# A change to a kernel

A Trainium2 kernel in Tile for eight cores. Each change is traced through the code before it is run; then its result is given, and at the end why.

## The inputs

From the reference program:

~~~python
kernel_name = 'mk_macaron_d1_jaxref_r8_e6e42c'
~~~

The reference program's inputs, by name, type and shape, before any split over the cores:

~~~text
L0_attn_x: bfloat16 [32, 256, 128]
L0_attn_norm_w: bfloat16 [128]
L0_attn_in_proj_w: bfloat16 [512, 128]
L0_attn_conv_w: bfloat16 [256, 1, 4]
L0_attn_conv_b: bfloat16 [256]
L0_attn_x_proj_w: bfloat16 [160, 256]
L0_attn_dt_proj_w: bfloat16 [256, 128]
L0_attn_dt_proj_b: bfloat16 [256]
L0_attn_A_log: bfloat16 [256, 16]
L0_attn_D_param: bfloat16 [256]
L0_attn_out_proj_w: bfloat16 [128, 256]
L0_ffn_Wg: bfloat16 [128, 8]
L0_ffn_bg: bfloat16 [8]
L0_ffn_W1: bfloat16 [8, 128, 128]
L0_ffn_b1: bfloat16 [8, 128]
L0_ffn_W2: bfloat16 [8, 128, 128]
L0_ffn_b2: bfloat16 [8, 128]
~~~

## The kernel

This version passes the check below.

~~~python
import heapq
from concourse import mybir
import concourse.bass as bass
from concourse.masks import make_identity
AF = mybir.ActivationFunctionType
OP = mybir.AluOpType
AX = mybir.AxisListType
BF = mybir.dt.bfloat16
F32 = mybir.dt.float32
ET = mybir.EngineType
H = 128
NS = 4
T = 256
E = 8
N = 16
BIG = 1.0e30
CORES = 8
DTT = BF
def input_shard_spec():
    return {"L0_attn_x": (("core_a", "core_b", "hbm"), None, None)}
def kernel(tc, ins, outs):
    with tc.sbuf_pool(name="const", bufs=1) as cp, tc.sbuf_pool(name="work", bufs=2) as wp, \
            tc.psum_pool(name="pmm", bufs=3) as pmm, tc.psum_pool(name="py", bufs=1) as py:
        with tc.manual_schedule(engines={ET.Activation, ET.PE, ET.DVE, ET.Pool}):
            Kern(tc, ins, outs, cp, wp, pmm, py).build()
class Kern:
    def __init__(self, tc, ins, outs, cp, wp, pmm, py):
        self.tc, self.nc, self.ins, self.out = tc, tc.nc, ins, outs[0]
        self.cp, self.wp, self.pmm, self.py = cp, wp, pmm, py
        self.last, self.keep = {}, []
    def c(self, shape, dt=BF, name="t"):
        return self.cp.tile(list(shape), dt, name=name)
    def w(self, shape, dt=BF, name="t", bufs=None):
        return self.wp.tile(list(shape), dt, name=name, tag=name, **({} if bufs is None else {"bufs": bufs}))
    def pm(self, shape, dt=F32, name="mm"):
        return self.pmm.tile(list(shape), dt, name=name, tag="mm")
    def after(self, ins, prev):
        if prev is not None:
            self.tc.add_manual_dep(ins.ins, prev.ins.name, mybir.DependencyInfo(
                mybir.DependencyClass.NoSync, mybir.DependencyReason.DATA), reason="order")
    def group(self, tile, mms, first=True, last=True):
        prev = self.last.get(id(tile))
        for i, (o, l, r) in enumerate(mms):
            ins = self.nc.tensor.matmul(o, l, r, start=(first and i == 0), stop=(last and i == len(mms) - 1))
            self.after(ins, prev)
            prev = ins
        self.last[id(tile)] = prev
        self.keep.append(tile)
        return prev
    def evac(self, eng, o, i):
        if eng == "act":
            return self.nc.scalar.copy(o, i)
        return self.nc.vector.tensor_copy(o, i)
    def load(self):
        nc, ins, c = self.nc, self.ins, self.c
        dma = nc.sync.dma_start
        self.x0 = c([128, 8, H], BF, "x0")
        xin = ins["L0_attn_x"].rearrange("s (p j) h -> p s (j h)", j=2)
        x0v = self.x0[:].rearrange("p (s j) h -> p s (j h)", s=NS)
        self.wg = c([128, E], BF, "wg")
        self.bg = c([128, E], BF, "bg")
        self.b2 = c([128, H], BF, "b2")
        b1 = c([E, H], BF, "b1")
        al = c([128, 2, N], BF, "al")
        self.w1 = c([128, E, H], BF, "w1")
        self.w2 = c([128, E, H], BF, "w2")
        cw, inw, nw = c([128, 2, 128, 4], BF, "cw"), c([128, 4, H], BF, "inw"), c([128, 1], BF, "nw")
        xpw, xpw2 = c([128, 2 * 128], BF, "xpw"), c([32, 2 * 128], BF, "xpw2")
        dtw, vec, ow = c([128, 2, 128], BF, "dtw"), c([128, 3, 2], BF, "vec"), c([128, 2 * 128], BF, "ow")
        nc.vector.memset(self.bg[:], 0.0)
        nc.vector.memset(self.b2[:], 0.0)
        dma(out=x0v[:, 0], in_=xin[:, 0])
        dma(out=x0v[:, 1], in_=xin[:, 1])
        dma(out=self.wg[:], in_=ins["L0_ffn_Wg"][:, :])
        dma(out=self.bg[0:1, :], in_=ins["L0_ffn_bg"][:][None, :])
        dma(out=x0v[:, 2:4], in_=xin[:, 2:4])
        dma(out=b1[:], in_=ins["L0_ffn_b1"][:, :])
        dma(out=al[:], in_=ins["L0_attn_A_log"].rearrange("(a p) n -> p a n", p=128))
        dma(out=self.w1[:], in_=ins["L0_ffn_W1"].rearrange("e h i -> h e i"))
        dma(out=cw[:].rearrange("p a d k -> p (a d k)"),
            in_=ins["L0_attn_conv_w"].rearrange("d o k -> (d o k)").partition_broadcast(128))
        dma(out=inw[:], in_=ins["L0_attn_in_proj_w"].rearrange("(a p) h -> p a h", p=128))
        dma(out=self.w2[:], in_=ins["L0_ffn_W2"].rearrange("e i h -> i e h"))
        dma(out=self.b2[0:E, :], in_=ins["L0_ffn_b2"][:, :])
        dma(out=nw[:], in_=ins["L0_attn_norm_w"][:][:, None])
        dma(out=xpw[:], in_=ins["L0_attn_x_proj_w"][0:128, :])
        dma(out=dtw[:], in_=ins["L0_attn_dt_proj_w"].rearrange("(a p) r -> p a r", p=128))
        dma(out=xpw2[:], in_=ins["L0_attn_x_proj_w"][128:160, :])
        for i, k in enumerate(["L0_attn_conv_b", "L0_attn_dt_proj_b", "L0_attn_D_param"]):
            dma(out=vec[:, i], in_=ins[k].rearrange("(a p) -> p a", p=128))
        dma(out=ow[:], in_=ins["L0_attn_out_proj_w"][:, :])
        self.raw = dict(b1=b1, inw=inw, cw=cw, nw=nw, vec=vec, xpw=xpw, xpw2=xpw2, dtw=dtw, al=al, ow=ow)
    def prep_ffn(self):
        nc, c, raw = self.nc, self.c, self.raw
        V = nc.vector
        self.idb = c([128, 128], BF, "idb")
        make_identity(nc, self.idb[:])
        self.warm = c([128, 128], BF, "warm")
        V.memset(self.warm[:].bitcast(F32), 0.0)
        self.mhalf = c([128, 16], F32, "mhalf")
        V.memset(self.mhalf[:], -0.5)
        self.ones = c([128, 128], BF, "ones")
        V.memset(self.ones[:].bitcast(F32), 0.0)
        V.memset(self.ones[0:1, :], 1.0)
        self.rev = c([128, E], F32, "rev")
        for e in range(E):
            V.memset(self.rev[:, e:e + 1], float(E - e))
        self.oh = [c([128, 4, 128], BF, "oh%d" % i) for i in range(2)]
        for o in self.oh:
            V.memset(o[:].rearrange("p g t -> p (g t)").bitcast(F32), 0.0)
        self.ohi = 0
        self.wbc = c([128, 2, 144], BF, "wbc")
        V.memset(self.wbc[:].rearrange("p a m -> p (a m)").bitcast(F32), 0.0)
        self.gb = c([128, E, H], BF, "gb")
        V.memset(self.gb[:].rearrange("p e h -> p (e h)").bitcast(F32), 0.0)
        self.idx = self.w([128, 128, N], BF, "cb", bufs=3)
        ea = c([128, 2, N], F32, "ea")
        self.A = c([128, 2, N], F32, "A")
        scr = c([128, 1], F32, "scr")
        nc.scalar.activation(scr[:], self.mhalf[:, 0:1], AF.Exp)
        nc.scalar.copy(self.idx[:], self.idb[:, :, None].to_broadcast([128, 128, N]))
        nc.scalar.activation(ea[:], raw["al"][:], AF.Exp)
        self.ea = ea
        nc.scalar.activation(scr[:], self.mhalf[:, 0:1], AF.Gelu)
    def prep_pool(self):
        nc, c, raw = self.nc, self.c, self.raw
        G = nc.gpsimd
        zero = self.w([128, 128, N], BF, "dg", bufs=4)
        G.memset(zero[:].rearrange("p t n -> p (t n)").bitcast(F32), 0.0)
        for g in (2, 3, 0, 1):
            nc.sync.dma_start(out=self.dgd[g], in_=zero[:])
        yield self.t(("G", 0.9))
        yield "r1"
        nc.gpsimd.affine_select(self.gb[0:E], raw["b1"][:, None, :].to_broadcast([E, E, H]), pattern=[[-1, E], [0, H]],
                                base=0, channel_multiplier=1, compare_op=OP.is_equal, fill=-BIG)
        self.set("gb")
        yield self.t(("G", 1.5))
        yield "xh4"
        self.nwf = c([128, 1], F32, "nwf")
        G.tensor_copy(self.nwf[:], raw["nw"][:])
        self.set("nw")
        G.tensor_scalar(self.A[:], self.ea[:], -1.0, 0.0, OP.mult, OP.add)
        self.set("A")
        vecf = c([128, 3, 2], F32, "vecf")
        G.tensor_copy(vecf[:], raw["vec"][:])
        self.convb, self.dtb, dpar = vecf[:, 0], vecf[:, 1], vecf[:, 2]
        self.set("vec")
        yield self.t(("G", 0.5))
        for s0 in (0, 2):
            G.memset(self.dA[s0][:].rearrange("p a s n t -> p (a s n) t")[:, :, 0:1], 0.0)
        yield self.t(("G", 0.56))
        self.dD = c([128, 2, 128], BF, "dD")
        for a in range(2):
            G.tensor_scalar(self.dD[:, a], self.idb[:], dpar[:, a:a + 1], 1.0, OP.mult, OP.mult)
        yield self.t(("G", 0.7))
        self.set("dD")
    def prep_mamba(self):
        nc, c, raw = self.nc, self.c, self.raw
        V = nc.vector
        yield "nw"
        yield "gelu0"
        inwT = c([128, 4, 128], BF, "inwT")
        self.wkT = c([128, 2, 4, 128], BF, "wkT")
        self.wzT = inwT[:, 2:4]
        p = self.pm([128, 4, 128], BF)
        for a in range(4):
            nc.tensor.transpose(p[:, a], raw["inw"][:, a], self.idb[:])
        yield self.t(("P", 0.3))
        V.tensor_scalar(inwT[:], p[:], self.nwf[:], None, OP.mult)
        yield self.t(("D", 0.4))
        for a in range(2):
            V.tensor_tensor(self.wkT[:, a], inwT[:, a, None, :].to_broadcast([128, 4, 128]),
                            raw["cw"][:, a].rearrange("p d k -> p k d"), OP.mult)
            yield self.t(("D", 0.6))
        self.set("wkT")
        p = self.pm([128, 2, 128], BF)
        for a in range(2):
            nc.tensor.transpose(p[:, a], raw["dtw"][:, a], self.idb[:])
        yield self.t(("P", 0.16))
        dtwT = c([128, 256], BF, "dtwT")
        yield "gelu1"
        nc.scalar.copy(dtwT[:], p[:].rearrange("p a b -> p (a b)"))
        yield self.t(("A", 0.3))
        self.wdt = c([128, 2, 256], BF, "wdt")
        p = self.pm([128, 2, 256], F32)
        for a in range(2):
            self.group(p, [(p[:, a], raw["xpw"][:, a * 128:(a + 1) * 128], dtwT[:])])
        yield self.t(("P", 0.27))
        V.tensor_copy(self.wdt[:], p[:])
        yield self.t(("D", 0.6))
        p = self.pm([128, 2, 32], BF)
        for a in range(2):
            nc.tensor.transpose(p[:, a], raw["xpw2"][:, a * 128:(a + 1) * 128], self.idb[0:32, 0:32])
        yield self.t(("P", 0.16))
        V.tensor_copy(self.wbc[:, :, 0:32], p[:])
        self.set("wx")
        yield "silu0"
        self.owT = c([128, 2, 128], BF, "owT")
        p = self.pm([128, 2, 128], BF)
        for a in range(2):
            nc.tensor.transpose(p[:, a], raw["ow"][:, a * 128:(a + 1) * 128], self.idb[:])
        yield self.t(("P", 0.16))
        V.tensor_copy(self.owT[:], p[:])
        self.set("owT")
    def stats(self, src, ng, two):
        nc = self.nc
        st = self.w([128, ng, 6], F32, "st")
        mv = self.w([128, ng, 2], F32, "mv", bufs=4)
        for g in range(ng):
            nc.vector.bn_stats(st[:, g], src[:, g])
        for g in range(ng):
            nc.vector.bn_aggr(mv[:, g], st[:, g])
        k = 2 if two else 1
        ve = self.w([128, k, ng], F32, "ve%d" % k)
        nc.vector.tensor_scalar(ve[:, 0], mv[:, :, 1], 1e-5, None, OP.add)
        if two:
            nc.vector.tensor_scalar(ve[:, 1], mv[:, :, 1], 1.0 + 1e-6, 1e-11, OP.mult, OP.add)
        yield self.t(("D", 0.31 * ng + (0.3 if two else 0.2)))
        r = self.w([128, k, ng], F32, "r%d" % k, bufs=4)
        nc.gpsimd.tensor_tensor(r[:].rearrange("p a b -> p (a b)"), ve[:].rearrange("p a b -> p (a b)"),
                                self.mhalf[:, 0:k * ng], OP.pow)
        end = self.t(("G", 0.35 + 0.165 * k * ng))
        if "scan" not in self.flags:
            yield end
        return mv, r
    def norm(self, src, mv, r, ng, eng):
        nc = self.nc
        xh = self.w([128, ng, H], BF, "xh")
        if eng == "dve":
            for g in range(ng):
                nc.vector.tensor_scalar(xh[:, g], src[:, g], mv[:, g, 0:1], r[:, g:g + 1], OP.subtract, OP.mult)
            yield self.t(("D", 0.22 * ng))
        else:
            nb = self.w([128, ng], F32, "nb")
            nc.gpsimd.tensor_tensor(nb[:], mv[:, :, 0], r, OP.mult)
            nc.gpsimd.tensor_scalar(nb[:], nb[:], -1.0, 0.0, OP.mult, OP.add)
            if eng == "act":
                yield self.t(("G", 0.4)) + self.margin()
                for g in range(ng):
                    nc.scalar.activation(xh[:, g], src[:, g], AF.Identity, bias=nb[:, g:g + 1], scale=r[:, g:g + 1])
                yield self.t(("A", 0.39 * ng))
            else:
                for g in range(ng):
                    nc.gpsimd.tensor_scalar(xh[:, g], src[:, g], r[:, g:g + 1], nb[:, g:g + 1], OP.mult, OP.add)
                yield self.t(("G", 0.42 * ng)) + self.margin()
        return xh
    def front(self, f, src, ng, eng, ev):
        nc, V = self.nc, self.nc.vector
        mv, r = yield from self.stats(src, ng, False)
        if "r" in f:
            self.set(f["r"])
        xh = yield from self.norm(src, mv, r[:, 0], ng, eng)
        if "xh" in f:
            self.set(f["xh"])
        if "tr" in f:
            yield f["tr"]
        p = self.pm([128, ng, 128], BF)
        for g in range(ng):
            nc.tensor.transpose(p[:, g], xh[:, g], self.idb[:])
        yield self.t(("P", 0.07 * ng))
        f["xhT"] = xhT = self.w([128, ng, 128], BF, "xhT", bufs=3)
        self.evac(ev, xhT[:], p[:])
        yield self.ev(ev, ng)
        lg = self.pm([128, ng, E])
        for g in range(ng):
            self.group(lg, [(lg[:, g], xhT[:, g], self.wg[:]), (lg[:, g], self.ones[:], self.bg[:])])
        yield self.t(("P", 0.1))
        if "early" in f:
            self.set("early")
            f["hps"] = hps = [self.pdb.tile([128, 4, T], F32, name="db") for _ in range(2)]
            for e in range(0, E, 2):
                self.group(hps[e // 4], [(hps[e // 4][:, (e + i) % 4], self.w1[:, e + i], xhT[:].rearrange("p g t -> p (g t)"))
                                         for i in range(2)], True, False)
            self.t(("P", 1.05))
        mx = self.w([128, ng], F32, "mx")
        key = self.w([128, ng, E], F32, "key")
        key2 = self.w([128, ng, E], F32, "key2")
        km = self.w([128, ng], F32, "km")
        oh = self.oh[self.ohi % 2]
        self.ohi += 1
        steps = [lambda: V.tensor_reduce(mx[:], lg[:], AX.X, OP.max),
                 lambda: V.tensor_tensor(key[:], lg[:], mx[:, :, None].to_broadcast([128, ng, E]), OP.is_ge),
                 lambda: V.tensor_tensor(key2[:], key[:], self.rev[:, None, :].to_broadcast([128, ng, E]), OP.mult),
                 lambda: V.tensor_reduce(km[:], key2[:], AX.X, OP.max),
                 lambda: V.tensor_tensor(oh[:, 0:ng, 0:E], key2[:], km[:, :, None].to_broadcast([128, ng, E]), OP.is_equal)]
        for n, st in enumerate(steps):
            st()
            if n == 4 or "scan" not in self.flags:
                yield self.t(("D", 0.09))
            else:
                self.t(("D", 0.22))
        p = self.pm([128, ng, 128], BF)
        for g in range(ng):
            nc.tensor.transpose(p[:, g], oh[:, g], self.idb[:])
        yield self.t(("P", 0.07 * ng))
        f["ohT"] = ohT = self.w([128, ng, 128], BF, "ohT", bufs=3)
        self.evac(ev, ohT[:], p[:])
        yield self.ev(ev, ng)
    def back(self, f, src, ng, dst, big=False, done=None, hold=None, split=False):
        nc = self.nc
        xhT, ohT = f["xhT"], f["ohT"]
        yield "gb"
        xf = xhT[:].rearrange("p g t -> p (g t)")
        of = ohT[:].rearrange("p g t -> p (g t)")
        per = 512 // (ng * 128)
        hts, ends = [], []
        if split:
            ypt = [self.py.tile([128, T], F32, name="yp") if g else self.pm([128, T]) for g in range(ng)]
            yps = [t[:, 0:H] for t in ypt]
        elif not hold:
            yp = self.pm([128, ng, H])
        ymm = lambda g, e: (yp[:, g], hts[e // per][:, e % per, g * 128:(g + 1) * 128], self.w2[:, e])
        fed = 0
        for e0 in range(0, E, per):
            if "hps" in f:
                hp2 = f["hps"][e0 // 4]
                hp = hp2[:, e0 % 4:e0 % 4 + 2]
                for e in (e0, e0 + 2) if e0 % 4 == 0 else ():
                    self.group(hp2, [(hp2[:, (e + i) % 4], self.gb[:, e + i], of) for i in range(2)], False, True)
            elif big:
                hp2 = self.phead.tile([128, per, ng * 128], F32, name="hp")
                hp = hp2[:]
            else:
                hp2 = self.pm([128, per, ng * 128])
                hp = hp2[:]
            for i in range(per if "hps" not in f else 0):
                self.group(hp2, [(hp[:, i], self.w1[:, e0 + i], xf), (hp[:, i], self.gb[:, e0 + i], of)])
            hT = self.w([128, per, ng * 128], BF, "hT", bufs=8)
            hts.append(hT)
            nc.scalar.activation(hT[:], hp, AF.Gelu)
            ends.append(self.t(("P", 0.26 if "hps" in f else 0.52), ("A", 0.48)) + self.now)
            if "hps" in f:
                continue
            yield max(0.3, self.free["P"] - self.now, ends[-2] + 0.2 - self.now if len(ends) > 1 and not big else 0.0)
            if e0 >= 2 * per and not hold:
                mm = [ymm(0, e) for e in range(fed, fed + per)]
                if fed == 0:
                    mm = [(yp[:, 0], ohT[:, 0], self.b2[:])] + mm
                self.group(yp, mm, fed == 0, False)
                self.t(("P", 0.07 * len(mm)))
                fed += per
        if done:
            self.set(done)
        if not split:
            yield max(0.0, ends[-1] - self.now)
        if split:
            for e0 in range(fed, E, per):
                for g in range(ng):
                    self.group(ypt[g], ([(yps[g], ohT[:, g], self.b2[:])] if e0 == 0 else []) +
                               [(yps[g], hts[e // per][:, e % per, g * 128:(g + 1) * 128], self.w2[:, e])
                                for e in range(e0, e0 + per)], e0 == 0, e0 + per == E)
            yield self.t(("P", 0.3))
        if hold:
            yield hold
            yp = self.pm([128, ng, H])
        if not split:
            if hold:
                for g in range(ng):
                    mm = [(yp[:, g], ohT[:, g], self.b2[:])] + [ymm(g, e) for e in range(E)]
                    for i in (0, 5):
                        self.group(yp, mm[i:i + 5], i == 0, i == 5)
                        self.t(("P", 0.32))
                        yield 0.6
            else:
              self.group(yp, ([] if fed else [(yp[:, 0], ohT[:, 0], self.b2[:])]) + [ymm(0, e) for e in range(fed, E)],
                       fed == 0, True)
            for g in range(1, 1 if hold else ng):
                if big:
                    self.t(("P", 0.3 if g == 1 else 0.6))
                else:
                    yield self.t(("P", 0.3 if g == 1 else 0.6))
                self.group(yp, [(yp[:, g], ohT[:, g], self.b2[:])] + [ymm(g, e) for e in range(E)])
            yield self.t(("P", 0.6))
        if done:
            self.set("y" + done[-1])
        dst = dst if isinstance(dst, list) else [(0, ng, dst)]
        for g0, n, d in dst:
            eng = nc.vector
            if split:
                for g in range(g0, g0 + n):
                    eng.scalar_tensor_tensor(d[:, g - g0], yps[g], 0.5, src[:, g], OP.mult, OP.add)
            else:
                eng.scalar_tensor_tensor(d, yp[:, g0:g0 + n], 0.5, src[:, g0:g0 + n], OP.mult, OP.add)
        end = self.t(("D", 0.1 + 0.13 * ng))
        if not hold:
            yield end
    def pre(self, ch, s0, q, ns, eng, ev, dgdma, gates, big=False):
        nc, V = self.nc, self.nc.vector
        ng = ns * 2
        w = ns * 0.12
        src = self.x1[:, (s0 + q) * 2:(s0 + q) * 2 + ng]
        mv, r = yield from self.stats(src, ng, True)
        xnT = self.w([128, ns, T + 3], BF, "xnT")
        nc.gpsimd.memset(xnT[:, :, 0:3], 0.0)
        xh = yield from self.norm(src, mv, r[:, 1], ng, eng)
        p = self.pm([128, ng, 128], BF)
        for g in range(ng):
            nc.tensor.transpose(p[:, g], xh[:, g], self.idb[:])
        yield self.t(("P", 0.07 * ng))
        self.evac(ev, xnT[:, :, 3:].rearrange("p s (t j) -> p s j t", j=2), p[:].rearrange("p (s j) t -> p s j t", j=2))
        yield self.ev(ev, ng)
        yield gates[0]
        yield "wkT"
        yield "vec"
        xp, sz, dt = ch["xp"], ch["sz"], ch["dt"]
        tile = (lambda: self.phead.tile([128, ns, T], F32, name="hp")) if big else (lambda: self.pm([128, ns, T]))
        sl = slice(q, q + ns)
        for a in range(2):
            p = tile()
            self.group(p, [(p[:], self.wkT[:, a, k], xnT[:, :, k:k + T]) for k in range(4)])
            nc.scalar.activation(xp[:, a, sl], p[:], AF.Silu, bias=self.convb[:, a:a + 1])
            self.t(("P", 4 * w), ("A", 0.15 + 2 * w))
            yield self.free["P"] - self.now
        for a in range(2):
            p = tile()
            self.group(p, [(p[:], self.wzT[:, a], xnT[:, :, 3:3 + T])])
            nc.scalar.activation(sz[:, a, sl], p[:], AF.Silu)
            self.t(("P", w), ("A", 0.05 + 2 * w))
            yield self.free["P"] - self.now
        self.set(gates[1])
        yield max(0.0, self.free["A"] - self.now)
        yield "wx"
        yield gates[2]
        for a in range(2):
            p = tile()
            self.group(p, [(p[:], self.wdt[:, k, a * 128:(a + 1) * 128], xp[:, k, sl]) for k in range(2)])
            nc.scalar.activation(dt[:, a, sl], p[:], AF.Softplus, bias=self.dtb[:, a:a + 1])
            end0 = self.now + self.t(("P", 2 * w), ("A", 0.15 + 2 * w))
            yield self.free["P"] - self.now
        self.set(gates[3])
        pb = self.pm([128, ng, N])
        xpv = xp[:].rearrange("p a s (t j) -> p a s j t", j=2)
        for g in range(ng):
            self.group(pb, [(pb[:, g], xpv[:, a, q + g // 2, g % 2], self.wbc[:, a, 0:N]) for a in range(2)])
        if s0 + q == 1:
            pc = self.pm([128, ns, T])
            self.group(pc, [(pc[:], self.wbc[:, a, N:N + 128], xp[:, a, sl]) for a in range(2)])
            self.t(("P", 2 * w))
            yield "pre0"
        else:
            yield self.t(("P", 0.1))
        bt = self.w([128, ng, N], BF, "bt")
        self.evac(ev, bt[:], pb[:])
        dgs = [self.w([128, 128, N], BF, "dg", bufs=4) for g in range(ng)]
        ch["dg"][q * 2:q * 2 + ng] = dgs
        if dgdma:
            dgd = self.dgd[:].rearrange("g a b n -> (g a b n)")
            diag = bass.AP(dgd.tensor, dgd.offset + (q * 2) * 128 * 2048, [[2048 + N, 128], [128 * 2048, ng], [1, N]])
            with nc.allow_non_contiguous_dma(reason="diagonal of B"):
                nc.sync.dma_start(out=diag, in_=bt[:])
            for g in range(ng):
                nc.sync.dma_start(out=dgs[g][:], in_=self.dgd[q * 2 + g])
        self.ev(ev, 1)
        if s0 + q != 1:
            pc = self.pm([128, ns, T])
            self.group(pc, [(pc[:], self.wbc[:, a, N:N + 128], xp[:, a, sl]) for a in range(2)])
            yield self.t(("P", 2 * w))
        ct = self.w([N, ns, T], BF, "ct")
        self.evac(ev, ct[:], pc[0:N])
        for s in range(ns):
            sg = s0 + q + s
            nc.sync.dma_start(out=self.cdram[sg], in_=ct[:, s])
            src_c = self.cdram[sg].rearrange("n t -> (n t)").partition_broadcast(128)
            cb = self.w([128, N, T], BF, "cb", bufs=3)
            ch["cb"][q + s] = cb
            nc.sync.dma_start(out=cb[:].rearrange("p n t -> p (n t)"), in_=src_c)
        self.ev(ev, ng)
        if not dgdma:
            V.tensor_tensor(dgs[0][:], self.idx[:], bt[:, 0, None, :].to_broadcast([128, 128, N]), OP.mult)
            self.t(("D", 1.15))
        yield max(0.0, end0 - self.now)
        u = self.w([128, 2, ns, T], BF, "u", bufs=1)
        V.tensor_tensor(u[:], dt[:, :, sl], xp[:, :, sl], OP.mult)
        self.t(("D", 0.33 * ns))
        self.set("u%d" % (s0 + q))
        if not dgdma:
            V.tensor_tensor(dgs[1][:], self.idx[:], bt[:, 1, None, :].to_broadcast([128, 128, N]), OP.mult)
            self.t(("D", 1.15))
        yield 0.15 + 0.33 * ns
        uT = ch["uT"]
        uv = u[:].rearrange("p a s (t j) -> p a s j t", j=2)
        for s in range(ns):
            p = self.pm([128, 2, 2, 128], BF)
            for j in range(2):
                for a in range(2):
                    nc.tensor.transpose(p[:, j, a], uv[:, a, s, j], self.idb[:])
            yield self.t(("P", 0.28))
            self.evac(ev, uT[:, (q + s) * 2:(q + s) * 2 + 2], p[:])
            yield self.ev(ev, 2)
            self.set("pre%d" % (s0 + q + s))
        r1p = self.w([128, ng], F32, "r1p")
        V.tensor_scalar(r1p[:], r[:, 0], 1.0, None, OP.add)
        mr = self.w([128, ng], F32, "mr")
        V.scalar_tensor_tensor(mr[:], mv[:, :, 0], -1.0, r[:, 0], OP.mult, OP.mult)
        self.t(("D", 0.14), ("A" if eng == "act" else "G", 0.42 * ng))
        for g in range(ng):
            if eng == "act":
                nc.scalar.activation(src[:, g], src[:, g], AF.Identity, bias=mr[:, g:g + 1], scale=r1p[:, g:g + 1])
            else:
                nc.gpsimd.tensor_scalar(src[:, g], src[:, g], r1p[:, g:g + 1], mr[:, g:g + 1], OP.mult, OP.add)
        self.set("res%d" % (s0 + q))
    def exps(self, ch, s0, gate):
        for a in range(2):
            yield gate[a]
            yield "A"
            self.t(("A", 1.28))
            sep = s0 == 0 and a == 0
            steps = [(0, 1, 0, 8), (0, 2, 8, N), (1, 2, 0, 8)] if sep else [(0, 2, 0, N)]
            for q0, q1, n0, n1 in steps:
                for n in range(n0, n1):
                    self.nc.scalar.activation(ch["dA"][:, a, q0:q1, n, 1:T], ch["dt"][:, a, q0:q1, 1:T], AF.Exp,
                                              scale=self.A[:, a, n:n + 1])
                    end = self.t(("A", 0.61 if q1 - q0 == 2 else 0.36))
                    if n % 4 == 3:
                        for q in range(q0, q1):
                            self.set("e%d_%d_%d" % (s0 + q, a, n - 3))
                    yield end - 0.3
            self.set("exps%d_%d" % (s0, a))
        self.set("exps%d" % s0)
    def scan(self, chs, on_dve):
        nc, V = self.nc, self.nc.vector
        units = [(s, a, n0) for s, a in ((0, 0), (1, 0), (0, 1), (1, 1), (2, 0), (2, 1), (3, 0), (3, 1))
                 for n0 in range(0, N, 4)]
        dbs, red, post, yps, ygs = {}, [], [], {}, {}
        def dbx(k):
            s, a, n0 = units[k]
            ch, q = chs[s // 2], s % 2
            dbs[k] = db = self.pdb.tile([128, 4, T], F32, name="db")
            idle = max(0.0, self.now - self.lastdb - 2.2)
            self.lastdb = self.now
            for _ in range(2 + min(2, int(idle / 0.35)) if k else 0):
                nc.tensor.matmul(db[:, 0], self.warm[:], self.warm[:, None, :].to_broadcast([128, 2, 128]), start=True, stop=True)
            dbv = db[:].rearrange("p n (t j) -> p n j t", j=2)
            for i in range(2):
                for j in range(2):
                    nc.tensor.matmul(dbv[:, 2 * i:2 * i + 2, j], ch["uT"][:, q * 2 + j, a],
                                     ch["dg"][q * 2 + j][:, :, n0 + 2 * i:n0 + 2 * i + 2].rearrange("p t n -> p n t"),
                                     start=True, stop=True)
        def reduce(k, hc):
            s, a, n0 = units[k]
            ch, q = chs[s // 2], s % 2
            if n0 == 0:
                yps[s, a] = self.py.tile([128, T], F32, name="yp")
            yp = yps[s, a]
            mms = [(yp[:], self.idb[:], hc[:, i]) for i in range(4)]
            if n0 == 0:
                mms = [(yp[:], self.dD[:, a], ch["xp"][:, a, q])] + mms
            self.group(yp, mms, n0 == 0, n0 == N - 4)
            if n0 == N - 4:
                post.append([tail(s, a), 0])
        def tail(s, a):
            ch, q = chs[s // 2], s % 2
            if a == 0:
                ygs[s] = self.w([128, 2, T], BF, "yg", bufs=3)
            yg = ygs[s]
            V.tensor_tensor(yg[:, a], yps[s, a][:], ch["sz"][:, a, q], OP.mult)
            self.t(("D", 0.33))
            if a == 0:
                return
            yield
            po = self.pm([128, 2, H])
            ygv = yg[:].rearrange("p a (t j) -> p a j t", j=2)
            for j in range(2):
                self.group(po, [(po[:, j], ygv[:, a, j], self.owT[:, a]) for a in range(2)])
            yield
            x1 = self.x1[:, s * 2:s * 2 + 2]
            V.tensor_tensor(x1, po[:], x1, OP.add)
            self.t(("D", 0.35))
            self.set("x%d" % s)
        def step_post(stages=(0, 1, 2)):
            for it in list(post):
                if it[1] in stages:
                    it[1] += 1
                    try:
                        next(it[0])
                    except StopIteration:
                        post.remove(it)
        yield "dD"
        yield "owT"
        gend = {}
        self.lastdb = self.now
        yield "sp1"
        yield "pre0"
        self.phead_cm.__exit__(None, None, None)
        self.pdb_cm = self.tc.psum_pool(name="pdb", bufs=2)
        self.pdb = self.pdb_cm.__enter__()
        dbx(0)
        self.t(("P", 0.6))
        yield "u1"
        for k, (s, a, n0) in enumerate(units):
            yield "pre%d" % s
            yield "e%d_%d_%d" % (s, a, n0)
            if k == 0:
                self.lastdb = self.now
                self.set("scan")
            if k + 1 < len(units) and "pre%d" % units[k + 1][0] in self.flags:
                dbx(k + 1)
            if k not in dbs:
                dbx(k)
            if post:
                step_post((0, 2))
                yield 0.0
            h = self.w([128, 4, T], BF, "h", bufs=3)
            hc = self.w([128, 4, T], BF, "hc", bufs=5)
            dA, cb = chs[s // 2]["dA"][:, a, s % 2, n0:n0 + 4], chs[s // 2]["cb"][s % 2][:, n0:n0 + 4]
            for half in ((slice(0, 2), slice(2, 4)) if k in on_dve else (slice(0, 4),)):
                V.tensor_tensor_scan(h[:, half].rearrange("p n t -> p (n t)"), dA[:, half].rearrange("p n t -> p (n t)"),
                                     dbs[k][:, half].rearrange("p n t -> p (n t)"), 0.0, OP.mult, OP.add)
                if k in on_dve:
                    V.tensor_tensor(hc[:, half], h[:, half], cb[:, half], OP.mult)
            self.t(("P", 0.75))
            end = self.t(("D", 2.18)) - 0.15 + self.now
            yield 0.8
            step_post((1,))
            yield 0.4
            while len(red) > 1:
                i = red[0][0]
                reduce(*red.pop(0))
                self.free["P"] = max(self.free["P"], gend[i]) + 0.6
            yield max(0.0, end - self.now)
            if k in on_dve:
                gend[k] = self.now + self.t(("D", 0.65))
            else:
                nc.gpsimd.tensor_tensor(hc[:], h[:], cb, OP.mult)
                gend[k] = self.now + self.t(("G", 2.08))
            red.append((k, hc))
        self.set("scanned")
        while red:
            reduce(*red.pop(0))
            yield 0.3
            step_post()
        while post:
            yield 0.5
            step_post()
        self.set("tail")
    def heat(self):
        while "u0" not in self.flags:
            if self.free["P"] < self.now + 0.1:
                self.dummies(1)
                self.t(("P", 0.18 if self.now < 8.5 else 0.12))
            yield 0.22 if self.now < 8.5 else 0.7 if self.now < 24.0 else 0.35
    def tailheat(self):
        yield "scanned"
        self.wtile = self.pdb.tile([128, 256], F32, name="db")
        heating = True
        while "m3" not in self.flags:
            if heating and "early" in self.flags:
                heating = False
                self.wtile = self.pm([128, T])
            if self.free["P"] < self.now + 0.1:
                self.dummies(1)
                self.t(("P", 0.12))
            yield 0.2
    def dummies(self, n):
        for _ in range(n):
            self.nc.tensor.matmul(self.wtile[:, 0:256], self.warm[:], self.warm[:, None, :].to_broadcast([128, 2, 128]), start=True, stop=True)
    def gather(self, s):
        tc, nc = self.tc, self.nc
        every = self.every[s]
        with tc.collective(replica_groups=[list(range(CORES))], shared_outs=[every[:]], sems=1) as cc:
            (recv,) = cc.sems
            inc = cc.remote_dma_broadcast_einops(every[:], self.mine[s][:], remote_sem=recv, repeat="R p f -> S p R f")
            cc.wait_inc(recv, inc, acquire=[every[:]])
        ov = self.out[:, :, :].rearrange("(r s) (p j) h -> s p r (j h)", s=NS, j=2)
        nc.sync.dma_start(out=ov[s], in_=every[:])
    def t(self, *ops):
        tm = self.now
        for e, d in ops:
            self.free[e] = tm = max(tm, self.free[e]) + d
            tm += 0.15
        return tm - self.now
    def margin(self):
        return 1.5 if "scan" in self.flags else 0.0
    def ev(self, eng, ng):
        return self.t(("A", 0.12 * ng + 0.05) if eng == "act" else ("D", 0.07 * ng + 0.08))
    def set(self, flag):
        self.flags.add(flag)
        for g in self.waiting.pop(flag, []):
            self.push(self.now, g)
    def push(self, t, g):
        self.seq += 1
        heapq.heappush(self.queue, (t, self.seq, g))
    def drive(self, *procs):
        self.flags, self.waiting, self.queue, self.seq, self.now = set(), {}, [], 0, 0.0
        self.free = dict(D=0.0, A=5.5, P=0.0, G=0.0)
        for t, g in procs:
            self.push(t, g)
        while self.queue:
            t, _, g = heapq.heappop(self.queue)
            self.now = max(t, self.now)
            while True:
                try:
                    r = next(g)
                except StopIteration:
                    break
                if isinstance(r, str):
                    if r in self.flags:
                        continue
                    self.waiting.setdefault(r, []).append(g)
                else:
                    self.push(self.now + max(r, 0.0), g)
                break
        assert not self.waiting, list(self.waiting)
    def chunk(self, s0):
        c = self.c
        return dict(xp=c([128, 2, 2, T], BF, "xp%d" % s0), sz=c([128, 2, 2, T], BF, "sz%d" % s0),
                    dt=c([128, 2, 2, T], DTT, "dt%d" % s0), cb=[None] * 2, dg=[None] * 4,
                    uT=c([128, 4, 2, 128], BF, "uT%d" % s0), dA=self.dA[s0])
    def build(self):
        nc, c = self.nc, self.c
        self.phead_cm = self.tc.psum_pool(name="phead", bufs=4)
        self.phead = self.phead_cm.__enter__()
        self.load()
        self.prep_ffn()
        self.x1 = c([128, 8, H], F32, "x1")
        self.cdram = nc.dram_tensor("cdram", [NS, N, T], BF)
        self.dgd = nc.dram_tensor("dgd", [4, 128, 128, N], BF)
        self.dA = {}
        for s0 in (0, 2):
            self.dA[s0] = c([128, 2, 2, N, T], BF, "dA%d" % s0)
        self.mine = [c([128, 2 * H], BF, "mine%d" % s) for s in range(NS)]
        self.every = [c([128, CORES, 2 * H], BF, "every%d" % s) for s in range(NS)]
        self.wtile = self.py.tile([128, 256], F32, name="yp")
        self.dummies(12)
        x0, x1 = self.x0, self.x1
        cA, cB = self.chunk(0), self.chunk(2)
        mv = lambda s: self.mine[s][:].rearrange("p (j h) -> p j h", j=2)
        def first(s, g0, g1, dgdma, gates):
            f = {"r": "r1"} if s == 1 else {}
            g = slice(2 * s, 2 * s + 2)
            yield from self.front(f, x0[:, g], 2, "dve", "dve")
            yield g0
            yield from self.back(f, x0[:, g], 2, x1[:, g], big=True, done=g1)
            yield from self.pre(cA, 0, s, 1, "dve", "dve", dgdma, gates, big=True)
        def second():
            f = {"xh": "xh4"}
            yield from self.front(f, x0[:, 4:8], 4, "act", "dve")
            yield "gelu1"
            yield from self.back(f, x0[:, 4:8], 4, x1[:, 4:8], big=True, done="geluB", hold="pre1")
            yield "pre1"
            yield from self.pre(cB, 2, 0, 2, "pool", "act", True, ("exps0_1", "siluB", "exps0_1", "spB"))
        def last(s, ns, eng, ev):
            f = {"early": True} if s == 3 else {}
            ng = 2 * ns
            for i in range(ns):
                yield "x%d" % (s + i)
            src = x1[:, 2 * s:2 * s + ng]
            yield from self.front(f, src, ng, eng, ev)
            yield "exps2"
            yield from self.back(f, src, ng, [(2 * i, 2, mv(s + i)) for i in range(ns)], split=s == 3)
            for i in range(ns):
                self.set("m%d" % (s + i))
        def out():
            yield "scanned"
            for s in range(NS):
                yield "m%d" % s
                self.gather(s)
        self.drive((2.1, first(0, "go", "gelu0", False, ("geluB", "silu0", "silu1", "sp0"))),
                   (2.6, first(1, "gelu0", "gelu1", True, ("geluB", "silu1", "silu1", "sp1"))),
                   (0.0, self.starter()), (1.0, self.prep_pool()), (1.0, self.prep_mamba()),
                   (4.2, second()), (2.6, self.heat()),
                   (0.0, self.exps(cA, 0, ("sp1", "sp1"))), (0.0, self.exps(cB, 2, ("pre3", "pre3"))),
                   (0.0, self.scan((cA, cB), (31,))),
                   (0.0, last(0, 2, "act", "act")), (0.0, last(2, 1, "act", "act")), (0.0, last(3, 1, "dve", "dve")),
                   (0.0, out()), (0.0, self.tailheat()))
        self.pdb_cm.__exit__(None, None, None)
    def starter(self):
        yield 0.1
        self.set("go")
~~~

## The check

Each version is built for the chip and then run in the instruction-level simulator with its race detector on. The run must end, and the outputs must be finite and agree with the reference within bounds. A version can fail by a data race, a semaphore race, a deadlock, NaN or inf, wrong values, a read of memory that it has not written, or a refusal by the build. The simulator fills memory that was never written with NaN and refuses most reads of bytes that still belong to an earlier tile. Tile gives a tile its slot at its first write; tiles of one tag take their slots in the order in which the code first writes them, while other ready work may be reordered; a deadlock over slots is found when the kernel is built.

## Change 1, to the kernel above

~~~diff
--- before.py
+++ after.py
@@ -223,6 +223,21 @@
         if "scan" not in self.flags:
             yield end
         return mv, r
+    def stats_act(self, src, ng, scr):
+        nc = self.nc
+        nm = self.w([128, ng], F32, "km")
+        ss = self.w([128, ng], F32, "mx")
+        for g in range(ng):
+            nc.scalar.activation(scr, src[:, g], AF.Identity, scale=-1.0 / H, accum_out=nm[:, g:g + 1])
+        for g in range(ng):
+            nc.scalar.activation(scr, src[:, g], AF.Square, bias=nm[:, g:g + 1], accum_out=ss[:, g:g + 1])
+        yield self.t(("A", 0.75 * ng))
+        ve = self.w([128, 1, ng], F32, "ve1")
+        nc.gpsimd.tensor_scalar(ve[:, 0], ss[:], 1.0 / H, 1e-5, OP.mult, OP.add)
+        r = self.w([128, 1, ng], F32, "r1", bufs=4)
+        nc.gpsimd.tensor_tensor(r[:, 0], ve[:, 0], self.mhalf[:, 0:ng], OP.pow)
+        self.t(("G", 0.5 + 0.165 * ng))
+        return nm, r
     def norm(self, src, mv, r, ng, eng):
         nc = self.nc
         xh = self.w([128, ng, H], BF, "xh")
@@ -232,8 +247,11 @@
             yield self.t(("D", 0.22 * ng))
         else:
             nb = self.w([128, ng], F32, "nb")
-            nc.gpsimd.tensor_tensor(nb[:], mv[:, :, 0], r, OP.mult)
-            nc.gpsimd.tensor_scalar(nb[:], nb[:], -1.0, 0.0, OP.mult, OP.add)
+            if len(mv.shape) == 2:
+                nc.gpsimd.tensor_tensor(nb[:], mv[:], r, OP.mult)
+            else:
+                nc.gpsimd.tensor_tensor(nb[:], mv[:, :, 0], r, OP.mult)
+                nc.gpsimd.tensor_scalar(nb[:], nb[:], -1.0, 0.0, OP.mult, OP.add)
             if eng == "act":
                 yield self.t(("G", 0.4)) + self.margin()
                 for g in range(ng):
@@ -246,7 +264,7 @@
         return xh
     def front(self, f, src, ng, eng, ev):
         nc, V = self.nc, self.nc.vector
-        mv, r = yield from self.stats(src, ng, False)
+        mv, r = yield from (self.stats_act(src, ng, f["act"]) if "act" in f else self.stats(src, ng, False))
         if "r" in f:
             self.set(f["r"])
         xh = yield from self.norm(src, mv, r[:, 0], ng, eng)
@@ -267,10 +285,13 @@
         yield self.t(("P", 0.1))
         if "early" in f:
             self.set("early")
-            f["hps"] = hps = [self.pdb.tile([128, 4, T], F32, name="db") for _ in range(2)]
+            ta, tb = self.pdb.tile([128, 4, T], F32, name="db"), self.pdb.tile([128, 4, T], F32, name="db")
+            t0 = self.pm([128, 2, T])
+            f["hps"] = hps = [(t0, t0[:]), (ta, ta[:, 0:2]), (ta, ta[:, 2:4]), (tb, tb[:, 0:2])]
             for e in range(0, E, 2):
-                self.group(hps[e // 4], [(hps[e // 4][:, (e + i) % 4], self.w1[:, e + i], xhT[:].rearrange("p g t -> p (g t)"))
-                                         for i in range(2)], True, False)
+                t, hp = hps[e // 2]
+                self.group(t, [(hp[:, i], self.w1[:, e + i], xhT[:].rearrange("p g t -> p (g t)")) for i in range(2)], True, False)
+            self.wtile = tb[:, 2]
             self.t(("P", 1.05))
         mx = self.w([128, ng], F32, "mx")
         key = self.w([128, ng, E], F32, "key")
@@ -296,7 +317,7 @@
         f["ohT"] = ohT = self.w([128, ng, 128], BF, "ohT", bufs=3)
         self.evac(ev, ohT[:], p[:])
         yield self.ev(ev, ng)
-    def back(self, f, src, ng, dst, big=False, done=None, hold=None, split=False):
+    def back(self, f, src, ng, dst, big=False, done=None, hold=None, split=False, late=None):
         nc = self.nc
         xhT, ohT = f["xhT"], f["ohT"]
         yield "gb"
@@ -313,10 +334,11 @@
         fed = 0
         for e0 in range(0, E, per):
             if "hps" in f:
-                hp2 = f["hps"][e0 // 4]
-                hp = hp2[:, e0 % 4:e0 % 4 + 2]
-                for e in (e0, e0 + 2) if e0 % 4 == 0 else ():
-                    self.group(hp2, [(hp2[:, (e + i) % 4], self.gb[:, e + i], of) for i in range(2)], False, True)
+                self.set("masked")
+                hp2, hp = f["hps"][e0 // 2]
+                for e in {0: (0,), 2: (2, 4), 4: (), 6: (6,)}[e0]:
+                    t, h = f["hps"][e // 2]
+                    self.group(t, [(h[:, i], self.gb[:, e + i], of) for i in range(2)], False, True)
             elif big:
                 hp2 = self.phead.tile([128, per, ng * 128], F32, name="hp")
                 hp = hp2[:]
@@ -350,6 +372,8 @@
                                [(yps[g], hts[e // per][:, e % per, g * 128:(g + 1) * 128], self.w2[:, e])
                                 for e in range(e0, e0 + per)], e0 == 0, e0 + per == E)
             yield self.t(("P", 0.3))
+        if late:
+            yield late
         if hold:
             yield hold
             yp = self.pm([128, ng, H])
@@ -642,11 +666,7 @@
     def tailheat(self):
         yield "scanned"
         self.wtile = self.pdb.tile([128, 256], F32, name="db")
-        heating = True
-        while "m3" not in self.flags:
-            if heating and "early" in self.flags:
-                heating = False
-                self.wtile = self.pm([128, T])
+        while "masked" not in self.flags:
             if self.free["P"] < self.now + 0.1:
                 self.dummies(1)
                 self.t(("P", 0.12))
@@ -740,14 +760,14 @@
             yield "pre1"
             yield from self.pre(cB, 2, 0, 2, "pool", "act", True, ("exps0_1", "siluB", "exps0_1", "spB"))
         def last(s, ns, eng, ev):
-            f = {"early": True} if s == 3 else {}
+            f = {"early": True} if s == 3 else {"act": self.mine[s][:, 0:H]}
             ng = 2 * ns
             for i in range(ns):
                 yield "x%d" % (s + i)
             src = x1[:, 2 * s:2 * s + ng]
             yield from self.front(f, src, ng, eng, ev)
             yield "exps2"
-            yield from self.back(f, src, ng, [(2 * i, 2, mv(s + i)) for i in range(ns)], split=s == 3)
+            yield from self.back(f, src, ng, [(2 * i, 2, mv(s + i)) for i in range(ns)], split=s == 3, late="x3" if s == 2 else None)
             for i in range(ns):
                 self.set("m%d" % (s + i))
         def out():
~~~

### Trace

1. Hunks in order.
 - `stats_act`: new ACT, Pool and tag use (`km`, `mx`, `ve1`, `r1`); it writes a scratch `scr`.
 - `norm`: a two-dimensional `mv` skips the negation.
 - `front`: selects `stats_act` when `f["act"]` is present.
 - `front`, early: the four partial hidden banks become one `mm` bank `t0`, two banks of `ta` and the first bank of `tb`; `self.wtile = tb[:, 2]`.
 - `back`: new `late` argument, sets `masked`, regroups the mask matmuls, adds `yield late`.
 - `tailheat`: runs until `masked`; its `pm` tile is gone.
 - `last`: scratch is `self.mine[s][:, 0:H]`; `late="x3"` for s=2.

2. Statistics values. The first ACT pass gives `nm` = sum(-x/128) = -mean. The second squares x + nm and sums to `ss`; Pool forms ss/128 + 1e-5 and raises it to -0.5. `nb` should be -mean*r, and `nm*r` is that without negation, so the branch is right. `r` is [128,1,ng] and `r[:, 0]` matches. The dve user (s=3) still gets three-dimensional `mv` from `stats`.

3. Legality. `scr` is [128,128] bf16 in SBUF, `src[:, g]` is [128,128] fp32, and `accum_out` is a [128,1] fp32 column. The Trainium skill (activation tables) states that the accumulator adds the fp32 results along the free dim, so bf16 scratch does not round the sum by that rule. Identity and Square are ordinary functions, and bias is a per-partition fp32 pointer. Pool touches only SBUF. What the builder does at the start of `accum_out` is not printed; an output that replaces is the natural reading, but it stays a residual risk.

4. Ordering of the scratch and `nm`. Are `nm[:, g]` (written by ACT, read by the next ACT pass) and the repeated write of `scr` ordered? Both are Tile tiles, so their RAW and WAW dependencies are recorded; manual order does not remove semaphores. `mine[s]` is rewritten in full by the final `scalar_tensor_tensor` before `gather(s)`, which is emitted after flag `m{s}`. For s=0, ns=2, scratch uses only `mine[0]`. Closed.

5. Tags `km` and `mx`, two slots each. In last(0), `nm` and `ss` are written, a yield of about 3 µs passes, then Pool reads `ss`, and `nb` reads `nm` before the next yield. The later `mx`, `km` of the same front come after those reads. last(2) starts at `x2`, eight scan units (about 17 µs) after `x1`; last(3) starts eight units later again. No two further tiles of either tag fall inside one life. Readers always precede the reuse in emission order, so there is no cycle.

6. PSUM space. `pmm` 3 banks, `py` 1, `pdb` 2 x 4 KiB = 4 banks; total 8, as before. At `early` `ta` and `tb` take both `db` slots. The holders are the last scan tile and the `tailheat` tile. Could a dummy hit the old heater tile after `tb` takes its slot? Between `self.set("early")` and `self.wtile = tb[:, 2]` there is no yield, so `tailheat` cannot run in between. Every later dummy goes to `tb[:, 2]`, and the old tile has no later accessor. Closed by `self.wtile = tb[:, 2]`.

7. Zero regions. Each entry [128,2,256] fp32 is 2 KiB, one bank: `t0`; `ta` 0:2; `ta` 2:4; `tb` 0:2. For e=0: matmul i=0 has start and clears the bank; i=1 has none and finds clear bits in its own columns, so it overwrites. The PSUM page of the Trainium skill says a `first_mm` clears only the 2 KiB bank of its output. Dummies with `start=True` write `tb[:, 2]`, the second bank of `tb`, so the partial for e=6,7 in the first bank survives.

8. Mask trips. e0=0: e=0 adds `gb` 0,1 to `t0`, gelu reads `t0`. e0=2: e=2 and 4 finish both banks of `ta`, gelu reads the first. e0=4: nothing is added, gelu reads `ta[:, 2:4]`, already masked. e0=6: `gb` 6,7 into `tb`, gelu reads it. All eight experts are masked once before their gelu. `group` keys on `id(t)`, and `keep` holds the tiles. Both ids of `ta` share one chain, which is merely stricter.

9. Bank conflict. `masked` is set before the first gelu, so `tailheat` emits no dummy after that; the gelus read other banks than `tb[:, 2]` in any case. Cross-engine access to one tile's bank is serialized by Tile.

10. Slots of `mm` with `t0` held. Does `late` create a cycle? last(2) writes its `yp` at e0=4 and e0=6, then waits for `x3` holding one of three slots. The tail of unit (3,1) needs one slot for `po`, whose reader is emitted soon; two remain. On `x3`, last(2) finishes: group, yield about 0.45, second group, yield about 0.75, then the read of `yp`, near T+1.2. last(3) reaches `early` only after stats (D busy to T+1.17, plus margin), norm 0.44, transposes, evacuation and logits, near T+2.8. Even if `yp` were still held, `p` and `lg` have readers emitted before the next need, leaving `yp`, `t0` and one slot.

11. Is last(0) also holding `yp` then? It waits `exps2`. The flags e2_1_12 and e3_1_12 are set together and unit 23 needs the first, so `exps2` precedes eight further units, about 17 µs. last(0)'s gelus and groups take about 8 µs. It is finished by `x3`. last(2)'s front and loop take around 12 µs from `x2`, so it too has reached the wait or is about to. Closed.

12. Other slots. `hT` has 8: four of last(2) held to `x3` plus four of last(3) fit. `xhT` and `ohT` have 3 each, with at most two alive then. `py` serves `ypt[1]` after the scan's last use. `ypt[0]` takes an `mm` slot alongside `t0`, leaving one.

13. Flags. `late` is a flag that the scan sets regardless of last(2), so it returns. `tailheat` never yields on `masked`, only polls, and last(3) does not depend on it. `out` still gets `m2` and `m3`. The final `assert not self.waiting` holds.

14. Weighing. No failing place was found. The riskiest new access is the heater in the second bank of `tb` beside a live partial sum; bank separation and the end at `masked` close it. What remains is the unprinted handling of `accum_out` and slot timing under the modelled clock. The forecast is a pass.

Verdict before the run: it passes the check (chance of passing: 79 in 100).

### Result

The version passed the check.

## Why change 1 passed

A near version read memory that it had not written, or went out of bounds:

~~~text
concourse.bass_interp.WorkerFailure: Worker process crashed during simulation: 1 (exit code 1), 2 (exit code 1), 3 (exit code 1), 4 (exit code 1), 5 (exit code 1), 7 (exit code 1), 8 (exit code 1)
Worker 1 raised RuntimeError: Attempt to read data for sbuf tensor mine3_192 (id: 41) accessed memory that's uninitialized
(The other workers' errors are in this exception's `raised`, and on stderr.)
~~~

From that version to this one:

~~~diff
--- before.py
+++ after.py
@@ -335,5 +335,5 @@
         for e0 in range(0, E, per):
             if "hps" in f:
-                self.set("m3")
+                self.set("masked")
                 hp2, hp = f["hps"][e0 // 2]
                 for e in {0: (0,), 2: (2, 4), 4: (), 6: (6,)}[e0]:
@@ -667,5 +667,5 @@
         yield "scanned"
         self.wtile = self.pdb.tile([128, 256], F32, name="db")
-        while "m3" not in self.flags:
+        while "masked" not in self.flags:
             if self.free["P"] < self.now + 0.1:
                 self.dummies(1)
~~~

The easiest place to break is the flag that stops the heater. `out()` runs `yield "m%d" % s` and then `self.gather(s)`, which emits a broadcast of `self.mine[s]`. So `m3` must be raised only after `back` has emitted the writes into `mv(3)`. Here only `last` raises it, in `self.set("m%d" % (s + i))` after `yield from self.back(...)`. The heater polls a name of its own, `while "masked" not in self.flags:`, and `out()` never waits on that name.

The near version raised `m3` inside `back`, at the first trip of the mask loop, before the gelus and the final `scalar_tensor_tensor`. `gather(3)` could then be emitted ahead of every write to `mine[3]`. Tile orders a read only after writes already traced, so the broadcast read bytes nobody had written: "sbuf tensor mine3_192 ... uninitialized". No `stats_act` scratch touches `mine[3]` either, since s=3 takes `{"early": True}`; the scratch lies only in `mine[0]` and `mine[2]`.

The new PSUM use holds as well. `self.wtile = tb[:, 2]` follows the early matmuls with no yield between, and puts dummies with `start=True` in the second bank of `tb`. The PSUM page says such a matmul clears bits only in the 2 KiB bank of its output, so the partial sum in `tb[:, 0:2]` stays.

On a chip. No chip run of this version is shown, and a pass in the simulator leaves that open.

The trace in hindsight. The forecast was right. Steps 6 to 8 decided the PSUM part; step 13 came nearest the deciding line with "`out` still gets `m2` and `m3`", but did not ask whether a flag is raised before `mine[3]` is written. Step 4 has that order, "emitted after flag `m{s}`", as part of its scratch check.

Step 9 holds: "`tailheat` emits no dummy after that; the gelus read other banks than `tb[:, 2]` in any case", and "Cross-engine access to one tile's bank is serialized by Tile" speaks of two engines, so the exception for two TensorE writes from different row tiles does not touch it.

Steps 10 and 11 rest on the modelled clock. The pass settles the doubts about slots and `accum_out` for the simulator.

To carry over. When a flag that stops a helper loop is raised earlier, list every process that yields on that name; if one of them emits a read such as `gather`, the flag must stay behind the emission of the writes it reads.
